# A change to a kernel

A Trainium2 kernel in raw Bass. Each change is traced through the code before it is run; then its result is given, and at the end why.

## The inputs

From the reference program:

~~~python
kernel_name = 'mk_flamingo_gated_d1_seqx_r8_f01f62'
~~~

The reference program's inputs, by name, type and shape:

~~~text
x: float32 [4, 256, 256]
fside_BxS2xS2_0: float32 [4, 256, 256]
ctx_1024: float32 [4, 256, 128]
g_xattn: float32 [1]
g_ffn: float32 [1]
L0_ffn_expert_wealth: float32 [8]
L0_ffn_conf_W: float32 [8, 256]
L0_ffn_conf_b: float32 [8]
L0_ffn_base_gate: float32 [256, 896]
L0_ffn_base_up: float32 [256, 896]
L0_ffn_base_down: float32 [896, 256]
L0_ffn_gate_A: float32 [8, 256, 64]
L0_ffn_gate_B: float32 [8, 64, 896]
L0_ffn_up_A: float32 [8, 256, 64]
L0_ffn_up_B: float32 [8, 64, 896]
L0_ffn_down_A: float32 [8, 896, 64]
L0_ffn_down_B: float32 [8, 64, 256]
~~~

## The kernel

This version passes the check below. Parts that the changes do not touch are left out, as marked.

~~~python
from contextlib import ExitStack
import concourse.bass as bass
from concourse import mybir
ALU = mybir.AluOpType
ACT = mybir.ActivationFunctionType
F32 = mybir.dt.float32
F32R = mybir.dt.float32r
I32 = mybir.dt.int32
U32 = mybir.dt.uint32
BF16 = mybir.dt.bfloat16
AX_X = mybir.AxisListType.X
P = 128
# ... lines 13 to 17 left out
GE = 2
# ... lines 19 to 21 left out
def products_of(m):
    def split_product(outs, hi, lo, whi, wlo, first, last):
        n = len(outs)
        for i in range(n):
            m.matmul(outs[i], hi, whi[i], start=first, stop=False, skip_group_check=True)
        for i in range(n):
            m.matmul(outs[i], hi, wlo[i], start=False, stop=False, skip_group_check=True)
        for i in range(n):
            ins = m.matmul(outs[i], lo, whi[i], start=False, stop=last, skip_group_check=True)
        return ins
    return split_product
def build(nc, x, fside, ctxw, g_xattn, g_ffn, wealth, conf_W, conf_b,
          base_gate, base_up, base_down, gate_A, gate_B, up_A, up_B, down_A, down_B, xn, gun, yg, out):
    NB, S, H = x.shape
    I2 = ctxw.shape[2]
    E, _, R = gate_A.shape
    I = base_gate.shape[1]
    ER = E * R
    SCALING = 16.0 / 64.0
    TB = S // P
    NT = NB * TB
    HC, EC, IC = H // P, ER // P, I // P
    IH = I // 2
    K = 2
    NG = K * NT
    PAIRS = NG * P
    G = E // GE
# ... lines 49 to 52 left out
    LATE = 2
    assert TB == 2 and HC == 2 and I2 == P and ER == 512 and IH <= 512 and fside.shape[1] == S
    stack = ExitStack()
    with stack:
        def sem(name):
            return stack.enter_context(nc.semaphore(name))
        def sb(name, shape, dt=F32, scope=stack):
            return scope.enter_context(nc.sbuf_tensor(name, shape, dt))
# ... lines 61 to 69 left out
        WdB = sb("WdB", [P, E, H], F32R)
        RING, RW = 4, 512
        raw = sb("raw", [P, RING, RW])
# ... lines 73 to 81 left out
        WB = sb("WB", [P, 2, E, I], F32R, wb_scope)
        base_scope = ExitStack()
        Wbase_hi = sb("Wbase_hi", [P, 2, HC, I], F32R, base_scope)
        Wbase_lo = sb("Wbase_lo", [P, 2, HC, I], F32R, base_scope)
        part1 = ExitStack()
        with part1:
# ... lines 88 to 135 left out
            slot = s1("slot", [P, NG, G])
# ... lines 137 to 176 left out
        with part2:
# ... lines 178 to 180 left out
            xT_hi = s2("xT_hi", [P, HC, P], F32R)
            xT_lo = s2("xT_lo", [P, HC, P], F32R)
            xa = s2("xa", [P, 2, GE, R])
# ... lines 184 to 187 left out
            gb = s2("gb", [P, I])
            hbuf = s2("hbuf", [P, I])
            hT_hi = s2("hT_hi", [P, IC, P], F32R)
            hT_lo = s2("hT_lo", [P, IC, P], F32R)
            zb = s2("zb", [P, GE, R])
# ... lines 193 to 195 left out
            nil = raw[:, 0, 0:H]
            icount = raw[:, 2:4, :].rearrange("p a w -> p (a w)")[:, 0:NT * P].bitcast(I32)
            latet = s2("latet", [P, LATE])
            onehot = s2("onehot", [P, LATE, NT * P], F32R)
        base_scope.close()
# ... lines 201 to 208 stand in the diff
            yr = sb("yr", [P, K, NT, H], F32, part3)
            y_hi = sb("y_hi", [P, LATE, H], F32R, part3)
            y_lo = sb("y_lo", [P, LATE, H], F32R, part3)
# ... lines 212 to 215 left out
        with psum:
            pG = ps("pG", [P, 2, 512], F32, psum)
            pU = ps("pU", [P, 2, 512], F32, psum)
            pT = ps("pT", [P, 2, 512], F32, psum)
            pY = ps("pY", [P, 512], F32, psum)
            pX = ps("pX", [P, 512], F32, psum)
# ... lines 222 to 225 left out
        d_raw = [sem(f"d_raw{i}") for i in range(RING)]
        s_ident, s_identb, s_tiebreak, s_expo = sem("s_ident"), sem("s_identb"), sem("s_tiebreak"), sem("s_expo")
        s_whi, s_wlo = sem("s_whi"), sem("s_wlo")
# ... lines 229 to 238 left out
        s_made, s_copied = sem("s_made"), sem("s_copied")
# ... lines 240 to 245 left out
        s_before, s_onesb, s_iota = sem("s_before"), sem("s_onesb"), sem("s_iota")
        s_before0 = sem("s_before0")
# ... lines 248 to 254 stand in the diff
        s_xT, s_xhi, s_xlo = sem("s_xT"), sem("s_xhi"), sem("s_xlo")
        s_A, s_xac, s_xaT, s_xahi, s_xalo = sem("s_A"), sem("s_xac"), sem("s_xaT"), sem("s_xahi"), sem("s_xalo")
        s_g, s_u, s_silu, s_h = sem("s_g"), sem("s_u"), sem("s_silu"), sem("s_h")
        s_hT, s_hhi, s_hlo = sem("s_hT"), sem("s_hhi"), sem("s_hlo")
        s_Wd = sem("s_Wd")
        s_down, s_zc, s_zT, s_zhi, s_zlo, s_y, s_yc = (sem("s_down"), sem("s_zc"), sem("s_zT"), sem("s_zhi"), sem("s_zlo"),
                                                       sem("s_y"), sem("s_yc"))
        d_rows = [[sem(f"d_rows{b}_{k}") for k in range(K)] for b in range(NB)]
# ... lines 263 to 267 left out
        chunks = []
        def view(n):
            return raw[:, n % RING, :]
        def add(moves, hi, lo, width):
            chunks.append((moves, hi, lo, width))
        def add_rows(source, hi, lo):
            for i in range(2):
                cols = slice(i * IH, (i + 1) * IH)
                add([(view(len(chunks))[:, 0:IH], source[:, cols])], hi[:, cols], lo[:, cols], IH)
        for gu, w in enumerate((base_gate, base_up)):
# ... lines 278 to 284 left out
        for gu, w in enumerate((gate_B, up_B)):
            for g in range(G):
                add_rows(w[GE * g:GE * (g + 1)].rearrange("e r i -> (e r) i"), WB[:, gu, GE * g, :], WB[:, gu, GE * g + 1, :])
        CH_B = len(chunks)
# ... lines 289 to 291 left out
        CH_DA = len(chunks)
# ... lines 293 to 295 left out
        CH_1 = len(chunks)
        for c0 in range(0, IC, 2):
            c1 = min(c0 + 2, IC)
            w = (c1 - c0) * H
            add([(view(len(chunks))[:, 0:w].rearrange("p (c h) -> p c h", h=H),
                  base_down[c0 * P:c1 * P, :].rearrange("(c p) h -> p c h", p=P))],
                Wd_hi[:, c0:c1, 0:H], Wd_lo[:, c0:c1, 0:H], w)
        NCH = len(chunks)
        landed = []
        for n in range(NCH):
            landed.append((landed[n - RING] if n >= RING else 0) + 16 * len(chunks[n][0]))
        PRE = NT - 2
        def results(b, k):
            g0 = (k * NT + TB * b) * P
            return yg[g0:g0 + TB * P, :].rearrange("(t p) h -> p t h", p=P)
        def late_bank(b):
            return (pG[:, 1, :], pU[:, 1, :], pT[:, 0, :], pT[:, 1, :])[b]
# ... lines 313 to 316 left out
        def is_mixed(j):
            return isinstance(j, int) and j < G
        def at(i, n=1):
# ... lines 320 to 325 stand in the diff
            return slice(0, 4) if i == 0 else slice(4, IC)
        def h_bank(i):
# ... lines 328 to 330 left out
        def _(sp):
            xv = x.rearrange("b (j p) h -> p (b j) h", p=P)
            for b in range(NB):
                sp.dma_start(xs_all[:, 2 * b:2 * b + 2, :], xv[:, 2 * b:2 * b + 2, :]).then_inc(d_x[b], 16)
            for b in range(NB):
                sp.wait_ge(d_x[b], 16)
            for n, (moves, _, _, _) in enumerate(chunks):
                if n >= RING:
# ... lines 339 to 368 stand in the diff
            sp.wait_ge(d_y, 16 * (PT - LATE))
            for b in range(NB):
                for k in range(K):
                    sp.dma_start(yr[:, k, TB * b:TB * (b + 1), :], results(b, k)).then_inc(d_rows[b][k], 16)
            ov = out.rearrange("b (j p) h -> b p j h", p=P)
            for b in range(NB):
                sp.wait_ge(s_sum, b + 1)
                sp.dma_start(ov[b], xs_all[:, TB * b:TB * (b + 1), :]).then_inc(d_out, 16)
            sp.wait_ge(d_out, 16 * NB)
        @block.gpsimd
        def _(pool):
# ... lines 380 to 402 left out
            def split_lo(n):
                _, hi, lo, width = chunks[n]
                src = raw[:, n % RING, 0:width]
                if n >= CH_DA:
                    src = src.rearrange("p (c h) -> p c h", h=H)
                pool.wait_ge(s_whi, n + 1)
                g.tensor_tensor(lo, src, hi, ALU.subtract).then_inc(s_wlo, 1)
            lo_done = [0]
            def lo(count):
                for _ in range(count):
                    split_lo(lo_done[0])
                    lo_done[0] += 1
            pool.wait_ge(s_expo, 2)
            exponents = expo[:, :].unsqueeze(1).to_broadcast([P, HC, 2])
            def rstd_of(b):
                pool.wait_ge(s_var, b + 1)
                vs = mv[:, TB * b:TB * (b + 1), 1]
                g.tensor_scalar(vs, vs, LN_EPS, None, ALU.add).then_inc(s_eps, 1)
# ... lines 421 to 428 left out
            def rstd2_of(b):
                pool.wait_ge(s_var2, b + 1)
                vs = mv2[:, TB * b:TB * (b + 1), 1]
                g.tensor_scalar(vs, vs, LN_EPS, None, ALU.add).then_inc(s_eps2, 1)
# ... lines 433 to 437 left out
            lo(1)
            roots(0)
            lo(4)
            roots(1)
            lo(1)
            roots(2)
            rstd_of(3)
            lo(5)
            roots2(0)
            roots(3)
            lo(3)
            roots2(1)
            lo(2)
            rstd2_of(0)
            lo(2)
            roots2(2)
            lo(1)
            roots2(3)
            lo(3)
            rstd2_of(1)
            lo(1)
# ... lines 459 to 465 stand in the diff
                g.indirect_dma_start(out=xin[:, :], out_offset=None, in_=xn,
                                     in_offset=bass.IndirectOffsetOnAxis(ap=tok[:, j:j + 1], axis=0)).then_inc(d_xin, 16)
            def gather_base(j):
# ... lines 469 to 475 stand in the diff
                g.indirect_dma_start(out=yg, out_offset=bass.IndirectOffsetOnAxis(ap=dest[:, j:j + 1], axis=0),
                                     in_=yb[:, :], in_offset=None).then_inc(d_y, 16)
# ... lines 478 to 482 left out
            gather(2)
            for i in range(3):
# ... lines 485 to 491 stand in the diff
                g.iota(icount[:, :], pattern=[[1, NT * P]], base=0, channel_multiplier=0).then_inc(s_prep, 1)
                g.tensor_copy(latet[:, :], tok[:, PT - LATE:PT]).then_inc(s_prep, 1)
                pool.wait_ge(s_prep, 1)
                for i in range(LATE):
                    g.indirect_dma_start(out=yg, out_offset=bass.IndirectOffsetOnAxis(ap=dest[:, PT - LATE + i:PT - LATE + i + 1], axis=0),
                                         in_=nil[:, :], in_offset=None).then_inc(d_nil, 16)
            def late_onehot(i):
                pool.wait_ge(s_prep, 3)
                g.tensor_scalar(onehot[:, i, :], icount[:, :], latet[:, i:i + 1], None, ALU.is_equal).then_inc(s_onehot, 1)
# ... lines 501 to 512 stand in the diff
                pool.wait_ge(s_out1, TB * (b + 1))
                pool.wait_ge(s_second, b + 1)
                bt = slice(TB * b, TB * (b + 1))
                g.tensor_tensor(xs_all[:, bt, :], xs_all[:, bt, :], yr[:, 1, bt, :], ALU.add).then_inc(s_both, 1)
        @block.scalar
        def _(act):
# ... lines 519 to 525 left out
            def split(count, end=CH_1):
                for _ in range(count):
                    if done[0] >= end:
                        break
                    n = done[0]
                    _, hi, _, width = chunks[n]
                    src = raw[:, n % RING, 0:width]
                    if n >= CH_DA:
                        src = src.rearrange("p (c h) -> p c h", h=H)
                    act.wait_ge(d_raw[n % RING], landed[n])
                    a.copy(hi, src).then_inc(s_whi, 1)
                    done[0] += 1
# ... lines 538 to 563 left out
            def w_row(b):
# ... lines 565 to 567 left out
                a.copy(rowb[:, 0, :], A[4 + b][:, 0:S]).then_inc(s_wrow, 1)
            def c_row(b):
# ... lines 570 to 572 left out
                a.copy(rowb[:, 1, :], A[4 + b][:, 0:S]).then_inc(s_crow, 1)
# ... lines 574 to 587 left out
            def resid(b):
                act.wait_ge(s_x2, TB * (b + 1))
                a.copy(xs_all[:, TB * b:TB * (b + 1), :].rearrange("p t h -> p (t h)"), A[b][:, :]).then_inc(s_resid, 1)
            def x2_hi(b):
                act.wait_ge(s_x2Tp, b + 1)
                a.dma_start(xn[b * S:(b + 1) * S, :].rearrange("(t p) h -> p t h", p=P), q1[:, b, 0:2, :]).then_inc(d_xn, 16)
                a.copy(x2T_hi[:, b].rearrange("p c s -> p (c s)"), A[4 + b][:, :]).then_inc(s_x2hi, 1)
            def unit_out(u):
                t, gu, i = unit_of(u)
                act.wait_ge(s_made, u + 1)
                k = u // 2
                if u == 0:
                    act.wait_ge(s_mm1, NB)
                if k >= 3 and i == 0:
                    act.wait_ge(d_bn[k % 3], 16 * (k // 3))
                a.copy(brow[:, k % 3, i * IH:(i + 1) * IH], unit_bank(u)[:, 0:IH]).then_inc(s_copied, 1)
                if i == 1:
                    act.wait_ge(s_copied, u + 1)
                    a.dma_start(gun[t * P:(t + 1) * P, gu * I:(gu + 1) * I], brow[:, k % 3, :]).then_inc(d_bn[k % 3], 16)
# ... lines 607 to 649 left out
            split(1)
# ... lines 651 to 655 left out
            unit_out(3)
            unit_out(4)
            split(1)
            c_row(3)
            split(1)
            unit_out(5)
            resid(2)
            split(2)
            x2_hi(2)
            unit_out(6)
            split(1)
            unit_out(7)
            resid(3)
            split(1)
            x2_hi(3)
# ... lines 671 to 702 stand in the diff
                    act.wait_ge(s_xaT, j)
                if is_mixed(j):
                    for e in range(GE):
                        ins = a.activation(xa[:, :, e, :], pX[:, H:2 * H].rearrange("p (a e r) -> p a e r", a=2, e=GE)[:, :, e, :],
                                           ACT.Copy, scale=mask[:, j, e:e + 1])
                else:
                    ins = a.activation(xa[:, :, :, :], pX[:, H:H + P].rearrange("p (a r) -> p a r", a=2).unsqueeze(2).to_broadcast([P, 2, GE, R]),
                                       ACT.Copy, scale=SCALING)
                ins.then_inc(s_xac, 1)
            def xa_hi(j, first=False):
                act.wait_ge(s_xaT, j + 1)
                if not first:
                    act.wait_ge(s_g, j)
                    act.wait_ge(s_u, j)
                a.copy(xaT_hi[:, :, :].rearrange("p a q -> p (a q)"), pX[:, H:H + 2 * P]).then_inc(s_xahi, 1)
            def expert(j):
                if is_mixed(j):
                    return GE * j
                return act.value_load(eid[0:1, at(j)], min_val=0, max_val=E - 1)
            def down_A_expert(j, i, e):
                if isinstance(j, int) and j == 0:
                    act.wait_ge(s_wlo, CH_DA)
                else:
                    act.wait_ge(s_down, j)
                to, w = ((Wd_hi, WdA_hi), (Wd_lo, WdA_lo))[i]
                a.copy(to[:, :, H:down_cols(j)], w[:, :, at(e, GE if is_mixed(j) else 1), :].rearrange("p c a r -> p c (a r)")).then_inc(s_Wd, 1)
            def silu(j):
                act.wait_ge(s_gadd, j)
                a.activation(gb[:, :], gb[:, :], ACT.Silu).then_inc(s_silu, 1)
            def h_hi(j, i, first=False):
# ... lines 733 to 735 left out
                a.copy(hT_hi[:, h_chunks(i), :].rearrange("p c q -> p (c q)"), h_bank(i)).then_inc(s_hhi, 1)
# ... lines 737 to 746 left out
            def z_hi(j, first=False):
                act.wait_ge(s_zT, j + 1)
                if not first:
                    act.wait_ge(s_y, j)
                a.copy(zT_hi[:, :], z_bank(j)).then_inc(s_zhi, 1)
            def y_out(j, first=False):
                act.wait_ge(s_y, j + 1)
                if not first:
                    act.wait_ge(d_y, 16 * j)
                a.copy(yb[:, :], pY[:, 0:H]).then_inc(s_yc, 1)
            def tile(j, back2=True, back3=True, last=False):
                e = expert(j - 1)
                down_A_expert(j - 1, 0, e)
                if back2:
                    z_hi(j - 2, not back3)
                if not last:
                    x_hi(j + 1)
                h_hi(j - 1, 0, not back2)
                down_A_expert(j - 1, 1, e)
                if back2:
                    y_out(j - 2, not back3)
                h_hi(j - 1, 1)
                if not last:
                    xa_out(j + 1)
                silu(j)
# ... lines 772 to 794 stand in the diff
            def late_hi(j, source):
                i = j - (PT - LATE)
                act.wait_ge(s_y, j + 1)
# ... lines 798 to 808 left out
            z_out(PT - 1, bank=pU[:, 0, 0:R])
# ... lines 810 to 814 left out
            late_hi(PT - 1, pG[:, 0, 0:H])
        @block.vector
        def _(dve):
# ... lines 818 to 844 left out
            def x_norm(b):
                dve.wait_ge(s_rstd, b + 1)
                for t in range(TB * b, TB * (b + 1)):
                    v.tensor_scalar(q1[:, b, t % TB, :], xs_all[:, t, :], mv[:, t, 0:1], rstd[:, t:t + 1],
                                    ALU.subtract, ALU.mult).then_inc(s_xn, 1)
# ... lines 850 to 905 left out
            def x1_rows(b):
# ... lines 907 to 914 left out
                v.tensor_tensor(xv_, xv_, xs_all[:, 2 * b:2 * b + 2, :], ALU.add).then_inc(s_x1, 1)
# ... lines 916 to 922 left out
            def x1_norm(b):
                dve.wait_ge(s_rstd2, b + 1)
                for t in range(TB * b, TB * (b + 1)):
                    v.tensor_scalar(q1[:, b, t % TB, :], A[b][:, t % TB * H:(t % TB + 1) * H], mv2[:, t, 0:1], rstd2[:, t:t + 1],
                                    ALU.subtract, ALU.mult).then_inc(s_x2, 1)
            def x2_lo(b):
                dve.wait_ge(s_x2hi, b + 1)
                v.tensor_tensor(x2T_lo[:, b].rearrange("p c s -> p (c s)"), A[4 + b][:, :],
                                x2T_hi[:, b].rearrange("p c s -> p (c s)"), ALU.subtract).then_inc(s_x2lo, 1)
            def cW_out():
# ... lines 933 to 935 left out
                v.tensor_tensor(cWT_lo[:, :, :], pc, cWT_hi[:, :, :], ALU.subtract).then_inc(s_cWT, 1)
# ... lines 937 to 1001 left out
            v.tensor_tensor(bids[:, :, :], A[1][:, 0:NT * E].rearrange("p (t e) -> p t e", t=NT), row(0), ALU.add).then_inc(s_logit, 1)
# ... lines 1003 to 1006 left out
            for k in range(K):
# ... lines 1008 to 1015 left out
                else:
                    v.tensor_tensor(dif[:, :], best[:, 0, :], best[:, 1, :], ALU.subtract).then_inc(s_dif, 1)
# ... lines 1018 to 1075 left out
            v.tensor_scalar(mask[:, :, 0], sorted_[:, 2, 0:G], -SCALING, SCALING, ALU.mult, ALU.add)
            link(v.scalar_tensor_tensor(out=destf[:, :], in0=sorted_[:, 0, :], scalar=float(P), in1=sorted_[:, 1, :],
                                        op0=ALU.mult, op1=ALU.add))
            link(v.tensor_tensor(sorted_[:, 3, :], sorted_[:, 3, :], fpad[:, :], ALU.mult))
            link(v.tensor_tensor(destf[:, :], destf[:, :], fpad[:, :], ALU.add))
            link(v.tensor_tensor(destf[:, :], destf[:, :], sorted_[:, 3, :], ALU.subtract))
            link(v.tensor_copy(dest[:, :], destf[:, :]))
            v.tensor_scalar(tok[:, :], dest[:, :], NT * P - 1, None, ALU.bitwise_and).then_inc(s_plan, 1)
# ... lines 1084 to 1088 left out
            for i in range(3):
                ins = v.tensor_copy(lateb[:, :, i, :], lates[:, :, :])
                if i < 2:
                    link(ins)
# ... lines 1093 to 1098 stand in the diff
            dve.wait_ge(s_share, 3)
# ... lines 1100 to 1107 stand in the diff
                                xaT_hi[:, :, :].rearrange("p a q -> p (a q)"), ALU.subtract).then_inc(s_xalo, 1)
            def halves(ap):
                return ap.rearrange("p (a i) -> p a i", a=2)
            def g_add(j, slot):
# ... lines 1112 to 1122 stand in the diff
                v.tensor_tensor(hbuf[:, :], hbuf[:, :], gb[:, :], ALU.mult).then_inc(s_h, 1)
            def h_lo(j, i):
                dve.wait_ge(s_hhi, 2 * j + i + 1)
                v.tensor_tensor(hT_lo[:, h_chunks(i), :].rearrange("p c q -> p (c q)"), h_bank(i),
                                hT_hi[:, h_chunks(i), :].rearrange("p c q -> p (c q)"), ALU.subtract).then_inc(s_hlo, 1)
            def z_lo(j):
                dve.wait_ge(s_zhi, j + 1)
                v.tensor_tensor(zT_lo[:, :], z_bank(j), zT_hi[:, :], ALU.subtract).then_inc(s_zlo, 1)
            def tile(j, slot, back2=True, last=False):
                if back2:
                    z_lo(j - 2)
                if not last:
                    x_lo(j + 1)
                h_lo(j - 1, 0)
                g_add(j, slot)
                h_lo(j - 1, 1)
                u_add(j, slot)
                if not last:
                    xa_lo(j + 1)
                h_mul(j)
            def late_lo(n):
                _, hi, lo, width = chunks[n]
# ... lines 1145 to 1165 stand in the diff
            tile(PT - 1, (PT - 1) % 2, last=True)
            def late_lo_rows(j, source):
                i = j - (PT - LATE)
                dve.wait_ge(s_yhi, i + 1)
                v.scalar_tensor_tensor(out=y_lo[:, i, :], in0=source, scalar=latew[:, i:i + 1], in1=y_hi[:, i, :],
                                       op0=ALU.mult, op1=ALU.subtract).then_inc(s_ylo, 1)
            def first_rows(b):
                dve.wait_ge(d_rows[b][0], 16)
                for t in range(TB * b, TB * (b + 1)):
                    v.scalar_tensor_tensor(out=xs_all[:, t, :], in0=yr[:, 0, t, :], scalar=share[:, 0, t:t + 1],
                                           in1=xs_all[:, t, :], op0=ALU.mult, op1=ALU.add).then_inc(s_out1, 1)
# ... lines 1177 to 1185 left out
            late_lo_rows(PT - 1, pG[:, 0, 0:H])
            for b in range(NB):
# ... lines 1188 to 1190 left out
                v.tensor_tensor(xs_all[:, bt, :], late_bank(b)[:, :].rearrange("p (t h) -> p t h", t=TB), xs_all[:, bt, :],
                                ALU.add).then_inc(s_sum, 1)
        @block.tensor
        def _(pe):
# ... lines 1195 to 1197 left out
            split_product = products_of(m)
# ... lines 1199 to 1286 left out
            def logits(b):
# ... lines 1288 to 1290 left out
                for t in range(TB * b, TB * (b + 1)):
                    q = slice((t % TB) * P, (t % TB + 1) * P)
                    for c in range(HC):
                        ins = split_product([A[1][:, t * E:(t + 1) * E]], x2T_hi[:, b, c, q], x2T_lo[:, b, c, q],
# ... lines 1295 to 1305 stand in the diff
                if u == 0:
                    pe.wait_ge(s_resid, 1)
                if u >= 2:
                    pe.wait_ge(s_copied, u - 1)
                if u % 8 == 0:
                    pe.wait_ge(s_x2lo, b + 1)
                for c in range(HC):
                    if t == 0:
                        pe.wait_ge(s_wlo, 2 * (gu * HC + c) + i + 1)
                    ins = split_product([unit_bank(u)[:, 0:IH]], x2T_hi[:, b, c, q], x2T_lo[:, b, c, q],
                                        [Wbase_hi[:, gu, c, i * IH:(i + 1) * IH]], [Wbase_lo[:, gu, c, i * IH:(i + 1) * IH]],
                                        c == 0, c == HC - 1)
                ins.then_inc(s_made, 1)
            def base(t):
                for u in range(4 * t, 4 * t + 4):
                    unit(u)
# ... lines 1322 to 1364 left out
            unit(0)
            unit(1)
            factors2(3)
            unit(2)
            q2_T(2)
            unit(3)
# ... lines 1371 to 1373 left out
            unit(4)
# ... lines 1375 to 1378 left out
            unit(5)
            logits(1)
            x2_T(2)
            unit(6)
            unit(7)
            logits(2)
            x2_T(3)
# ... lines 1386 to 1392 stand in the diff
            pe.wait_ge(s_onesb, 1)
            CNT = NG * E
            pf = pickb[:, :, :].rearrange("p g e -> p (g e)")
            m.matmul(A[7][:, 0:CNT], beforeb[:, :], pf, start=True, stop=True)
            for d in range(1, NG):
                m.matmul(A[7][:, d * E:CNT], onesb[:, :], pf[:, 0:CNT - d * E], start=False, stop=True, skip_group_check=True)
# ... lines 1399 to 1405 stand in the diff
            for g in range(NG):
# ... lines 1407 to 1413 stand in the diff
            for g in range(NG):
                ins = m.matmul(A[6][:, 256:256 + 3 * LATE], atrow[:, g, :], lateb[:, g].rearrange("p a i -> p (a i)"),
                               start=(g == 0), stop=(g == NG - 1))
            ins.then_inc(s_latep, 1)
            def expert(j):
                if is_mixed(j):
                    return GE * j
                return pe.value_load(eid[0:1, at(j)], min_val=0, max_val=E - 1)
            def x_T(j):
                pe.wait_ge(d_xin, 16 * (j + 1))
                if not (isinstance(j, int) and j == 0):
                    pe.wait_ge(s_xalo, j)
                for c in range(HC):
                    ins = m.transpose(pX[:, c * P:(c + 1) * P], xin[:, c * P:(c + 1) * P], ident[:, :])
                ins.then_inc(s_xT, 1)
            def project_A(j, e):
# ... lines 1430 to 1439 stand in the diff
                for gu in range(2):
                    ins = m.transpose(pX[:, H + gu * P:H + (gu + 1) * P], xa[:, gu].rearrange("p e r -> p (e r)"), ident[:, :])
                ins.then_inc(s_xaT, 1)
            def expand_B(j, gu, i, e, first=False):
                if i == 0:
# ... lines 1445 to 1460 stand in the diff
                    ins = m.matmul(to, x_lo, wsl, start=False, stop=True, skip_group_check=True)
                if i == 1:
                    ins.then_inc((s_g, s_u)[gu], 1)
            def h_T(j, i, first=False):
                if i == 0:
                    pe.wait_ge(s_h, j + 1)
                if not first:
                    pe.wait_ge(s_hlo, 2 * j - 1 + i)
                for c in range(IC)[h_chunks(i)]:
                    ins = m.transpose(pT[:, i, (c % 4) * P:(c % 4 + 1) * P], hbuf[:, c * P:(c + 1) * P], ident[:, :])
                ins.then_inc(s_hT, 1)
            def down_products(j, chunks_, first=False):
                if chunks_[0] == 0:
                    pe.wait_ge(s_Wd, 2 * (j + 1))
                    if first:
                        pe.wait_ge(s_wlo2, NCH - CH_1)
# ... lines 1477 to 1487 left out
            def z_T(j):
                pe.wait_ge(s_zc, j + 1)
                own = isinstance(j, int) and j == PT - 1
                m.matmul(z_bank(j), zb[:, :, :].rearrange("p e r -> p (e r)"), ident[:, :], start=own, stop=own,
                         is_transpose=True, skip_group_check=True).then_inc(s_zT, 1)
            def last_down_A(e):
                pe.wait_ge(s_uadd, PT - 1)
                pe.wait_ge(s_hhi, 2 * PT)
                wsl = [w[:, :, at(e), :].rearrange("p c a r -> p c (a r)") for w in (WdA_hi, WdA_lo)]
                for i in range(2):
                    for c in range(IC):
                        m.matmul(pU[:, 0, 0:R], hT_hi[:, c, :], wsl[i][:, c, :], start=(i == 0 and c == 0), stop=False,
                                 skip_group_check=True)
                pe.wait_ge(s_hlo, 2 * PT)
                for c in range(IC):
                    ins = m.matmul(pU[:, 0, 0:R], hT_lo[:, c, :], wsl[0][:, c, :], start=False, stop=(c == IC - 1),
                                   skip_group_check=True)
                ins.then_inc(s_down, 1)
            def last_down(chunks_):
                pe.wait_ge(s_gadd, PT - 1)
                for c in chunks_:
                    split_product([pG[:, 0, 0:H]], hT_hi[:, c, :], hT_lo[:, c, :],
                                  [Wd_hi[:, c, 0:H]], [Wd_lo[:, c, 0:H]], c == 0, c == IC - 1)
# ... lines 1511 to 1517 stand in the diff
                    wsl = WdB[:, at(e), :].rearrange("p a w -> p (a w)")
                    m.matmul(to, zT_hi[:, :], wsl, start=False, stop=False, skip_group_check=True)
                    ins = m.matmul(to, zT_lo[:, :], wsl, start=False, stop=True, skip_group_check=True)
# ... lines 1521 to 1541 stand in the diff
                if not last:
# ... lines 1543 to 1566 stand in the diff
            with pe.Fori(G + 4, PT - 2, 2) as j:
                tile(j)
                tile(j + 1)
            tile(PT - 1, last=True)
# ... lines 1571 to 1573 left out
            down_B_products(PT - 2, expert(PT - 2))
            last_down_A(expert(PT - 1))
# ... lines 1576 to 1578 left out
            down_B_products(PT - 1, expert(PT - 1), pG[:, 0, 0:H])
            pe.wait_ge(s_onehot, LATE)
            for i in range(LATE):
                pe.wait_ge(s_ylo, i + 1)
                for b in range(NB):
                    for y in (y_hi, y_lo):
                        for t in range(TB):
                            q = (TB * b + t) * P
                            ins = m.matmul(late_bank(b)[:, t * H:(t + 1) * H], onehot[:, i, q:q + P], y[:, i, :],
# ... lines 1588 to 1607 left out
    for name, rows, cols in (("normed", tokens, shape[2]), ("base_products", tokens, 2 * inputs['L0_ffn_base_gate'].shape[1]),
                             ("results", pairs + 128 * tiles, shape[2])):
# ... lines 1610 to 1614 left out
~~~

## The check

Each version is built for the chip and then run in the instruction-level simulator with its race detector on. The run must end, and the outputs must be finite and agree with the reference within bounds. A version can fail by a data race, a semaphore race, a deadlock, NaN or inf, wrong values, a read of memory that it has not written, or a refusal by the build. The simulator fills memory that was never written with NaN and refuses most reads of bytes that still belong to an earlier tile.

## Change 1, to the kernel above

~~~diff
--- before.py
+++ after.py
@@ -201,8 +201,7 @@
         bin_scope = ExitStack()
         with bin_scope:
             bin_ = sb("bin", [P, 2, 2, I], F32, bin_scope)
-            turn_B = sb("turn_B", [P, 2, I], F32, bin_scope)
-            turn_dB = sb("turn_dB", [P, G, H], F32, bin_scope)
+            held_B = sb("held_B", [P, 2, 2, I], F32R, bin_scope)
         wb_scope.close()
         part3 = ExitStack()
         with part3:
@@ -248,7 +247,7 @@
         s_pickb, s_rank, s_atrow, s_attrib, s_sorted, s_plan = (sem("s_pickb"), sem("s_rank"), sem("s_atrow"), sem("s_attrib"),
                                                                sem("s_sorted"), sem("s_plan"))
         d_xin, d_y = sem("d_xin"), sem("d_y")
-        d_lower, d_turned = sem("d_lower"), sem("d_turned")
+        s_held, s_crossed, s_turned = sem("s_held"), sem("s_crossed"), sem("s_turned")
         d_bin = [sem("d_bin0"), sem("d_bin1")]
         s_gadd, s_uadd = sem("s_gadd"), sem("s_uadd")
         s_direct = sem("s_direct")
@@ -320,6 +319,13 @@
             return slice(i, i + n) if isinstance(i, int) else bass.ds(i, n)
         def down_cols(j):
             return H + (GR if is_mixed(j) else R)
+        def pair_B(g, a):
+            return WB[:, :, GE * g + a, :]
+        def pair_dB(a):
+            return WdB[:, a:E:GE, :]
+        held_dB = onehot[R:P, 0, 0:G * H].rearrange("p (g h) -> p g h", g=G)
+        x0_hi, x0_lo = hT_lo[:, 0:HC, :], hT_lo[:, HC:2 * HC, :]
+        CH_P = CH_B + 4
         def z_bank(j):
             return pX[:, 0:P] if isinstance(j, int) and j == PT - 1 else pY[:, H + GR:H + GR + P]
         def h_chunks(i):
@@ -339,30 +345,6 @@
                     sp.wait_ge(s_wlo, min(n - RING + 1, CH_1))
                 for dst, src in moves:
                     sp.dma_start(dst, src).then_inc(d_raw[n % RING], 16)
-            def lower_out(to, w):
-                sp.dma_start(to[0:R], w(0)[R:P]).then_inc(d_lower, 16)
-                sp.dma_start(to[R:P], w(1)[0:R]).then_inc(d_lower, 16)
-            def crossed_in(w, held):
-                sp.dma_start(w(0)[R:P], held[R:P]).then_inc(d_turned, 16)
-                sp.dma_start(w(1)[0:R], held[0:R]).then_inc(d_turned, 16)
-            def pair_B(g):
-                return lambda a: WB[:, :, GE * g + a, :].bitcast(F32)
-            def pair_dB(a):
-                return WdB[:, a:E:GE, :].bitcast(F32)
-            sp.wait_ge(s_wlo, CH_1)
-            sp.wait_ge(s_direct, 1)
-            lower_out(turn_dB, pair_dB)
-            for g in range(G):
-                if g:
-                    sp.wait_ge(d_turned, 32 * g)
-                lower_out(turn_B, pair_B(g))
-                sp.wait_ge(d_lower, 32 * (g + 2))
-                sp.wait_ge(s_g, g + 1)
-                sp.wait_ge(s_u, g + 1)
-                crossed_in(pair_B(g), turn_B)
-            sp.wait_ge(d_turned, 32 * G)
-            sp.wait_ge(s_y, G)
-            crossed_in(pair_dB, turn_dB)
             sp.wait_ge(s_u, PT)
             sp.wait_ge(s_g, PT)
             sp.wait_ge(d_nil, 16 * LATE)
@@ -459,7 +441,7 @@
             rstd2_of(2)
             lo(3)
             rstd2_of(3)
-            lo(11)
+            lo(CH_P - lo_done[0])
             def gather(j):
                 if j:
                     pool.wait_ge(s_xT, j)
@@ -469,7 +451,7 @@
                 if j >= 3:
                     pool.wait_ge(s_gadd, j - 2)
                     pool.wait_ge(s_uadd, j - 2)
-                g.indirect_dma_start(out=bin_[:, j % 2].rearrange("p a i -> p (a i)"), out_offset=None, in_=gun,
+                g.indirect_dma_start(out=bin_[:, (j + 1) % 2].rearrange("p a i -> p (a i)"), out_offset=None, in_=gun,
                                      in_offset=bass.IndirectOffsetOnAxis(ap=tok[:, j:j + 1], axis=0)).then_inc(d_bin[j % 2], 16)
             def scatter(j):
                 pool.wait_ge(s_yc, j + 1)
@@ -485,7 +467,13 @@
                 pool.wait_ge(d_bn[i], 16 * len(range(i, 2 * NT, 3)))
             pool.wait_ge(s_direct, 1)
             gather_base(1)
+            pool.wait_ge(s_direct, 2)
             gather_base(2)
+            def hold_B(g):
+                if g >= 2:
+                    pool.wait_ge(s_turned, g - 1)
+                nc.gpsimd.tensor_copy(held_B[R:P, g % 2], pair_B(g, 0)[R:P]).then_inc(s_held, 1)
+            hold_B(0)
             def late_rows():
                 pool.wait_ge(s_wlo2, NCH - CH_1)
                 g.memset(nil[:, :], 0.0).then_inc(s_prep, 1)
@@ -501,12 +489,17 @@
             for j in range(3, PT + 4 - LATE):
                 if j < PT:
                     gather(j)
+                if j - 2 < G:
+                    hold_B(j - 2)
                 if j >= 4:
                     scatter(j - 4)
                 if j < PT:
                     gather_base(j)
-                if j == 6:
+                if j == G + 2:
+                    g.tensor_copy(held_dB, pair_dB(0)[R:P]).then_inc(s_held, 1)
                     late_rows()
+                if j == 8:
+                    pool.wait_ge(s_turned, G + 1)
                 if 8 <= j < 8 + LATE:
                     late_onehot(j - 8)
             for b in range(NB):
@@ -671,32 +664,29 @@
             split(1)
             unit_out(8)
             unit_out(9)
-            split(2)
+            split(1)
             act.wait_ge(s_logit, 1)
             a.activation(bids[:, :, :], bids[:, :, :], ACT.Sigmoid).then_inc(s_sig, 1)
+            split(1)
             for u in range(10, 13):
                 unit_out(u)
-            for u in range(13, 18):
+            for u in range(13, 17):
                 unit_out(u)
                 split(1)
             act.wait_ge(s_dif, 1)
             a.activation(share[:, 0, :], dif[:, :], ACT.Sigmoid).then_inc(s_share, 1)
             a.activation(share[:, 1, :], dif[:, :], ACT.Sigmoid, scale=-1.0).then_inc(s_share, 1)
-            for u in range(18, 21):
-                unit_out(u)
-                split(1)
-            for u in range(21, 4 * NT - 1):
+            for u in range(17, 27):
                 unit_out(u)
             act.wait_ge(s_plan, 1)
             act.wait_ge(d_xn, 16 * NB)
             act.wait_ge(s_share, 3)
             def x_hi(j):
                 act.wait_ge(s_xT, j + 1)
-                if not (isinstance(j, int) and j == 0):
+                first = isinstance(j, int) and j == 0
+                if not first:
                     act.wait_ge(s_A, j)
-                if isinstance(j, int) and j == 1:
-                    act.wait_ge(s_direct, 1)
-                a.copy(xT_hi[:, :, :].rearrange("p c q -> p (c q)"), pX[:, 0:H]).then_inc(s_xhi, 1)
+                a.copy((x0_hi if first else xT_hi[:, :, :]).rearrange("p c q -> p (c q)"), pX[:, 0:H]).then_inc(s_xhi, 1)
             def xa_out(j):
                 act.wait_ge(s_A, j + 1)
                 if not (isinstance(j, int) and j == 0):
@@ -772,23 +762,40 @@
                 if not last:
                     xa_hi(j + 1)
                 z_out(j - 1, not back2)
+            def cross_B(g):
+                act.wait_ge(s_held, g + 1)
+                act.wait_ge(s_g, g + 1)
+                act.wait_ge(s_u, g + 1)
+                a.copy(pair_B(g, 0)[R:P], pair_B(g, 1)[0:R]).then_inc(s_crossed, 1)
             x_hi(0)
+            unit_out(27)
+            xa_out(0)
+            unit_out(28)
+            split(1)
+            xa_hi(0, first=True)
+            unit_out(29)
+            unit_out(30)
+            x_hi(1)
             unit_out(4 * NT - 1)
-            xa_out(0)
-            xa_hi(0, first=True)
+            xa_out(1)
+            split(NCH - CH_1, NCH)
+            xa_hi(1)
             a.activation(warm[:, :], gates[:, 0:1], ACT.Silu).then_inc(s_warm, 1)
-            x_hi(1)
             for i in range(3):
                 act.wait_ge(d_bn[i], 16 * len(range(i, 2 * NT, 3)))
-            act.wait_ge(s_g, 1)
+            act.wait_ge(s_direct, 1)
             a.activation(gb[:, :].rearrange("p (a i) -> p a i", a=2), pG[:, :, 0:IH], ACT.Silu).then_inc(s_silu, 1)
-            xa_out(1)
-            xa_hi(1)
-            split(NCH - CH_1, NCH)
             tile(1, back2=False)
-            tile(2, back3=False)
-            for j in range(3, G + 2):
-                tile(j)
+            cross_B(0)
+            for j in range(2, G + 2):
+                tile(j, back3=(j > 2))
+                if j < G:
+                    cross_B(j - 1)
+                if j == G - 1:
+                    cross_B(j)
+            act.wait_ge(s_held, G + 1)
+            act.wait_ge(s_y, G)
+            a.copy(pair_dB(0)[R:P], pair_dB(1)[0:R]).then_inc(s_crossed, 1)
             with act.Fori(G + 2, PT - 1) as j:
                 tile(j)
             tile(PT - 1, last=True)
@@ -1093,6 +1100,16 @@
                     link(v.tensor_tensor(lates[:, :, :], lates[:, :, :], lateb[:, :, i, :], ALU.subtract))
                 else:
                     ins.then_inc(s_lateb, 1)
+            def split_lo(n):
+                _, hi, lo, width = chunks[n]
+                src = raw[:, n % RING, 0:width]
+                if n >= CH_DA:
+                    src = src.rearrange("p (c h) -> p c h", h=H)
+                dve.wait_ge(s_whi, n + 1)
+                dve.wait_ge(s_wlo, n)
+                v.tensor_tensor(lo, src, hi, ALU.subtract).then_inc(s_wlo, 1)
+            for n in range(CH_P, CH_1 - 1):
+                split_lo(n)
             dve.wait_ge(s_latep, 1)
             v.tensor_reduce(latew[:, :], A[6][:, 256:256 + 3 * LATE].rearrange("p (a i) -> p i a", a=3), AX_X, ALU.add).then_inc(s_latew, 1)
             dve.wait_ge(s_plan, 1)
@@ -1100,8 +1117,10 @@
             dve.wait_ge(d_xn, 16 * NB)
             def x_lo(j):
                 dve.wait_ge(s_xhi, j + 1)
-                v.tensor_tensor(xT_lo[:, :, :].rearrange("p c q -> p (c q)"), pX[:, 0:H],
-                                xT_hi[:, :, :].rearrange("p c q -> p (c q)"), ALU.subtract).then_inc(s_xlo, 1)
+                first = isinstance(j, int) and j == 0
+                x_hi, x_lo_ = (x0_hi, x0_lo) if first else (xT_hi[:, :, :], xT_lo[:, :, :])
+                v.tensor_tensor(x_lo_.rearrange("p c q -> p (c q)"), pX[:, 0:H], x_hi.rearrange("p c q -> p (c q)"),
+                                ALU.subtract).then_inc(s_xlo, 1)
             def xa_lo(j):
                 dve.wait_ge(s_xahi, j + 1)
                 v.tensor_tensor(xaT_lo[:, :, :].rearrange("p a q -> p (a q)"), pX[:, H:H + 2 * P],
@@ -1112,11 +1131,11 @@
                 dve.wait_ge(s_g, j + 1)
                 dve.wait_ge(d_bin[slot], 8 * j + (0, 8)[slot])
                 dve.wait_ge(s_h, j)
-                v.tensor_tensor(halves(gb[:, :]), pG[:, :, 0:IH], halves(bin_[:, slot, 0, :]), ALU.add).then_inc(s_gadd, 1)
+                v.tensor_tensor(halves(gb[:, :]), pG[:, :, 0:IH], halves(bin_[:, 1 - slot, 0, :]), ALU.add).then_inc(s_gadd, 1)
             def u_add(j, slot):
                 dve.wait_ge(s_u, j + 1)
                 dve.wait_ge(s_hT, 2 * j)
-                v.tensor_tensor(halves(hbuf[:, :]), pU[:, :, 0:IH], halves(bin_[:, slot, 1, :]), ALU.add).then_inc(s_uadd, 1)
+                v.tensor_tensor(halves(hbuf[:, :]), pU[:, :, 0:IH], halves(bin_[:, 1 - slot, 1, :]), ALU.add).then_inc(s_uadd, 1)
             def h_mul(j):
                 dve.wait_ge(s_silu, j + 1)
                 dve.wait_ge(s_uadd, j)
@@ -1145,21 +1164,29 @@
                 dve.wait_ge(s_whi, n + 1)
                 v.tensor_tensor(lo, raw[:, n % RING, 0:width].rearrange("p (c h) -> p c h", h=H), hi, ALU.subtract).then_inc(s_wlo2, 1)
             dve.wait_ge(s_resid, NB)
+            def turn_B(g):
+                dve.wait_ge(s_crossed, g + 1)
+                v.tensor_copy(pair_B(g, 1)[0:R], held_B[R:P, g % 2]).then_inc(s_turned, 1)
             x_lo(0)
             xa_lo(0)
+            split_lo(CH_1 - 1)
             x_lo(1)
+            for n in range(CH_1, NCH):
+                late_lo(n)
+            xa_lo(1)
             for i in range(3):
                 dve.wait_ge(d_bn[i], 16 * len(range(i, 2 * NT, 3)))
-            dve.wait_ge(s_u, 1)
+            dve.wait_ge(s_direct, 2)
             dve.wait_ge(s_silu, 1)
             v.tensor_tensor(halves(hbuf[:, :]), pU[:, :, 0:IH], halves(gb[:, :]), ALU.mult).then_inc(s_h, 1)
-            xa_lo(1)
-            for n in range(CH_1, NCH):
-                late_lo(n)
-            tile(1, 1, back2=False)
-            tile(2, 0)
-            for j in range(3, G + 2):
-                tile(j, j % 2)
+            for j in range(1, G + 2):
+                tile(j, j % 2, back2=(j > 1))
+                if j < G:
+                    turn_B(j - 1)
+                if j == G - 1:
+                    turn_B(j)
+            dve.wait_ge(s_crossed, G + 1)
+            v.tensor_copy(pair_dB(1)[0:R], held_dB).then_inc(s_turned, 1)
             with dve.Fori(G + 2, PT - 2, 2) as j:
                 tile(j, 0)
                 tile(j + 1, 1)
@@ -1295,11 +1322,12 @@
                                             [cWT_hi[:, c, :]], [cWT_lo[:, c, :]], c == 0, c == HC - 1)
                 if b == NB - 1:
                     ins.then_inc(s_conf, 1)
-            def base_product(gu, c, x_hi, x_lo, last):
-                pp = (pG, pU)[gu]
-                return split_product([pp[:, i, 0:IH] for i in range(2)], x_hi, x_lo,
-                                     [Wbase_hi[:, gu, c, i * IH:(i + 1) * IH] for i in range(2)],
-                                     [Wbase_lo[:, gu, c, i * IH:(i + 1) * IH] for i in range(2)], c == 0, last)
+            def direct(gu):
+                for c in range(HC):
+                    ins = split_product([(pG, pU)[gu][:, i, 0:IH] for i in range(2)], x0_hi[:, c, :], x0_lo[:, c, :],
+                                        [Wbase_hi[:, gu, c, i * IH:(i + 1) * IH] for i in range(2)],
+                                        [Wbase_lo[:, gu, c, i * IH:(i + 1) * IH] for i in range(2)], False, c == HC - 1)
+                ins.then_inc(s_direct, 1)
             def unit(u):
                 t, gu, i = unit_of(u)
                 b, q = t // TB, slice((t % TB) * P, (t % TB + 1) * P)
@@ -1386,7 +1414,7 @@
             unit(8)
             unit(9)
             logits(3)
-            for u in range(10, 18):
+            for u in range(10, 14):
                 unit(u)
             pe.wait_ge(s_pickb, 1)
             pe.wait_ge(s_before, 2)
@@ -1399,7 +1427,7 @@
             for g in range(NG):
                 ins = m.matmul(A[7][:, CNT:CNT + E], onesb[:, :], pickb[:, g, :], start=False, stop=(g == NG - 1), skip_group_check=True)
             ins.then_inc(s_rank, 1)
-            for u in range(18, 24):
+            for u in range(14, 21):
                 unit(u)
             pe.wait_ge(s_atrow, 1)
             pe.wait_ge(s_attrib, 1)
@@ -1407,7 +1435,7 @@
                 ins = m.matmul(A[6][:, 0:4 * PT], atrow[:, g, :], attrib[:, g].rearrange("p a j -> p (a j)"),
                                start=(g == 0), stop=(g == NG - 1))
             ins.then_inc(s_sorted, 1)
-            for u in range(24, 4 * NT - 1):
+            for u in range(21, 27):
                 unit(u)
             pe.wait_ge(s_plan, 1)
             pe.wait_ge(s_lateb, 1)
@@ -1430,10 +1458,11 @@
                 pe.wait_ge(s_xlo, j + 1)
                 n = GE if is_mixed(j) else 1
                 to = pX[:, H:H + n * P].rearrange("p (a r) -> p a r", a=2)
+                x_hi, x_lo = (x0_hi, x0_lo) if isinstance(j, int) and j == 0 else (xT_hi, xT_lo)
                 for c in range(HC):
                     wsl = [w[:, c].rearrange("p a g (b r) -> p a (g b) r", b=GE)[:, :, at(e, n), :].rearrange("p a b r -> p a (b r)")
                            for w in (WA_hi, WA_lo)]
-                    ins = split_product([to], xT_hi[:, c, :], xT_lo[:, c, :], [wsl[0]], [wsl[1]], c == 0, c == HC - 1)
+                    ins = split_product([to], x_hi[:, c, :], x_lo[:, c, :], [wsl[0]], [wsl[1]], c == 0, c == HC - 1)
                 ins.then_inc(s_A, 1)
             def xa_T(j):
                 pe.wait_ge(s_xac, j + 1)
@@ -1445,16 +1474,17 @@
                     pe.wait_ge(s_xalo, j + 1)
                     if first:
                         pe.wait_ge(s_wlo, CH_B)
+                        pe.wait_ge(s_copied, 4 * NT - 1)
                     elif isinstance(j, int) and j == 1:
                         pe.wait_ge((s_silu, s_h)[gu], 1)
                     else:
                         pe.wait_ge((s_gadd, s_uadd)[gu], j - 1)
                     if isinstance(j, int) and j == G:
-                        pe.wait_ge(d_turned, 32 * G)
+                        pe.wait_ge(s_turned, G)
                 to, cols = (pG, pU)[gu][:, i, 0:IH], slice(i * IH, (i + 1) * IH)
                 x_hi, x_lo = xaT_hi[:, gu, :], xaT_lo[:, gu, :]
                 if is_mixed(j):
-                    ins = split_product([to], x_hi, x_lo, [WB[:, gu, e, cols]], [WB[:, gu, e + 1, cols]], not first, True)
+                    ins = split_product([to], x_hi, x_lo, [WB[:, gu, e, cols]], [WB[:, gu, e + 1, cols]], True, not first)
                 else:
                     wsl = WB[:, gu, at(e), cols].rearrange("p a w -> p (a w)")
                     m.matmul(to, x_hi, wsl, start=True, stop=False, skip_group_check=True)
@@ -1511,7 +1541,7 @@
             def down_B_products(j, e, to=pY[:, 0:H]):
                 pe.wait_ge(s_zlo, j + 1)
                 if isinstance(j, int) and j == G:
-                    pe.wait_ge(d_turned, 32 * (G + 1))
+                    pe.wait_ge(s_turned, G + 1)
                 if is_mixed(j):
                     ins = split_product([to], zT_hi[:, :], zT_lo[:, :], [WdB[:, e, :]], [WdB[:, e + 1, :]], False, True)
                 else:
@@ -1521,21 +1551,22 @@
                 ins.then_inc(s_y, 1)
             def tile(j, back2=True, last=False):
                 e = expert(j)
+                gate_first = last or not back2
                 expand_B(j, 0, 0, e)
                 if not last:
                     x_T(j + 1)
                 if back2:
                     z_T(j - 2)
+                if gate_first:
+                    expand_B(j, 0, 1, e)
                 h_T(j - 1, 0, not back2)
-                if last:
-                    expand_B(j, 0, 1, e)
                 expand_B(j, 1, 0, e)
-                if not last:
+                if not gate_first:
                     expand_B(j, 1, 1, e)
                 h_T(j - 1, 1, not back2)
                 if back2:
                     down_B_products(j - 2, expert(j - 2))
-                expand_B(j, 1 if last else 0, 1, e)
+                expand_B(j, 1 if gate_first else 0, 1, e)
                 if not last:
                     project_A(j + 1, expert(j + 1))
                 down_products(j - 1, range(0, 3), not back2)
@@ -1543,24 +1574,23 @@
                     xa_T(j + 1)
                 down_products(j - 1, range(3, IC), not back2)
             x_T(0)
-            unit(4 * NT - 1)
+            unit(27)
             pe.wait_ge(s_wlo, CH_A)
             project_A(0, expert(0))
-            for c in range(HC):
-                base_product(1, c, xT_hi[:, c, :], xT_lo[:, c, :], False)
+            unit(28)
             xa_T(0)
+            unit(29)
+            unit(30)
+            x_T(1)
+            unit(4 * NT - 1)
+            project_A(1, expert(1))
+            for gu in range(2):
+                for i in range(2):
+                    expand_B(0, gu, i, expert(0), True)
+            xa_T(1)
             pe.wait_ge(s_copied, 4 * NT)
-            for c in range(HC):
-                ins = base_product(0, c, xT_hi[:, c, :], xT_lo[:, c, :], False)
-            ins.then_inc(s_direct, 1)
-            x_T(1)
-            e = expert(0)
-            expand_B(0, 0, 0, e, True)
-            expand_B(0, 0, 1, e, True)
-            project_A(1, expert(1))
-            expand_B(0, 1, 0, e, True)
-            expand_B(0, 1, 1, e, True)
-            xa_T(1)
+            direct(0)
+            direct(1)
             tile(1, back2=False)
             for j in range(2, G + 4):
                 tile(j)
~~~

### Trace

1. Hunks in order.
- Allocation: `turn_B`, `turn_dB` go; `held_B [P,2,2,I]` F32R comes beside `bin_`.
- Semaphores: `d_lower`, `d_turned` go; `s_held`, `s_crossed`, `s_turned` come.
- Views: `pair_B`, `pair_dB`, `held_dB` (in `onehot`), `x0_hi/x0_lo` (in `hT_lo`), `CH_P`.
- SP: the turning DMAs go.
- Pool: `lo` stops at `CH_P`; `gather_base` uses slot `(j+1)%2`; `hold_B`, `held_dB` copies; wait before `late_onehot`.
- ACT: fewer splits, units 27..31 interleaved, `cross_B`.
- DVE: `split_lo`, `x_lo(0)` into x0, `bin_[1-slot]`, `turn_B`.
- PE: `direct` after `expand_B(0)`, unit ranges moved, start/stop flags, `tile` order for j=1 and for the last tile.

2. Sizes. R=64 from SCALING, ER=512, so E=8, G=4, NT=8, H=256, 32 units. `held_dB` takes G*H=1024 elements of `onehot`'s 1024 columns, partitions 64:128. x0 takes four 128-column chunks of `hT_lo`, which has IC chunks, with IC at least 4 by `slice(4, IC)`. Both fit.

3. Where does `held_B` lie? `base_scope.close()` precedes `bin_scope`, so under stack placement `bin_` (4I words) takes `Wbase_hi` (4I words) and `held_B` takes `Wbase_lo`. Slot 0 of `bin_` is then the gate half, slot 1 the up half. `gather_base(1)` writes slot 0 after `s_direct>=1`, which `direct(0)` raises; `gather_base(2)` writes slot 1 after `s_direct>=2`; `hold_B(0)` follows the latter. The swapped slots match this aliasing, and all units precede `direct` on PE, whose matmuls complete in order. DVE reads `bin_[:, 1 - slot]` with slot=j%2, the same slot. `d_bin[1]>=16` at j=1 and `d_bin[0]>=16` at j=2 agree. Closed.

4. Turning values. Old: w0[R:P] gets w1[0:R], w1[0:R] gets old w0[R:P]. New: Pool holds w0[R:P], ACT copies w1[0:R] to w0[R:P], DVE copies the held rows to w1[0:R]. Same result. Operands are SBUF, 64 partitions starting at 0 or 64; GpSimd touches no PSUM and copies on its own partitions.

5. Turning order. Pool: hold 0, then j=3,4,5 give hold 1,2,3; j=6 gives `held_dB`, so `s_held` ends at 5=G+1. ACT `cross_B(g)` waits `s_held`, `s_g`, `s_u >= g+1`: PE has finished tile g. ACT crosses 0 after tile 1, 1 after tile 2, 2 and 3 after tile 3. DVE turns with the same schedule. `hold_B(2)` waits `s_turned 1`, `hold_B(3)` waits 2, the users of slots 0 and 1. PE `expand_B(4)` waits `s_turned 4`. No reuse is unguarded.

6. Does step 5 form a cycle? `cross_B(3)` needs `s_held 4`: Pool j=5 needs `s_xT 5`, raised by `x_T(4)` in PE tile 3, plus j=4's `s_gadd 2`. Neither needs DVE tile 4. For `held_dB`, Pool j=6 needs `s_xT 6`, `s_yc 3`, `s_gadd 4`, all from tile 4; ACT then needs `s_y 4`, from PE tile 5. DVE turns after tile 5, and PE waits `s_turned 5` in tile 6. At j=8 Pool waits `s_turned 5` before `late_onehot(0)` overwrites the held rows. Closed.

7. Flags. `split_product(..., first, last)`: for j=0, start=True, stop=False; `direct` then uses start=False and stops at c==HC-1. Each bank is opened once by `expand_B`, on all 128 partitions and the same IH columns, so `direct` accumulates (the Trainium skill's PSUM page: a matmul without first_mm adds where the bit is set). Other mixed tiles get start=True and stop=True, as before. Silu waits `s_direct 1`, the DVE product `s_direct 2`.

8. Does `expand_B(0)` overwrite an uncopied unit? The wait is `s_copied 31`, so unit 31 may still be uncopied. `unit_bank` is left out. Unit 0 waits `s_resid 1`, which points to A[0], probably pG bank 0, for even units; A[1] holds logits during units 5 to 9, so odd units are elsewhere. Unit 1 adds no resid wait, and unit 0's `s_x2lo 1` frees A[4], probably pT bank 0. Unit 31 would lie there, and `s_copied 32` stands before `direct` and the first `h_T`. The printed lines fit, but do not prove it.

9. Hi/lo chunks and ring. `s_wlo` now has two incrementers, but DVE waits `s_wlo>=n` before each, so they are chained. The old Pool calls printed sum to 26+11=37. With 8 base, 4 A and 16 B chunks CH_B=28 and CH_P=32; with CH_1=37, IC=7 gives 7 down-A and 2 down-B chunks. DVE takes 32..35, then 36 later.

10. Could the ring lock? Chunk 36 loads only at `s_wlo>=33`, DVE's `split_lo(32)`, which follows the sort on PE. PE `unit(19)` before the sort needs `unit_out(17)`. If ACT tried hi(36) before `unit_out(17)`, a cycle would close. ACT has six splits there and one after `unit_out(28)`. With 30 done earlier, these are 30..35 then 36: hi(35) needs only `s_wlo 32`, all from Pool. The earlier count is partly left out; the deferred last split is the first past this limit. Six against the old ten is possible because `split` breaks at CH_1.

11. ACT/PE opening. PE: x_T(0), 27, project 0, 28, xa_T(0), 29, 30, x_T(1), 31. `unit(27)` needs `s_copied 26`, `unit(29)` 28, `unit(31)` 30; ACT supplies out 26 beforehand, out 27 before xa_out(0), out 28 before xa_hi(0), out 29 before x_hi(1). `x_T(1)` needs `s_xalo 1`; DVE gives it before `split_lo(36)`. `xa_hi(1)` needs `s_g 1` and `s_u 1`, raised before `xa_T(1)`. PE's early `s_pickb` wait after unit 13 depends on the sigmoid, which ACT does before out 10. No cycle.

12. x0 lifetime. `project_A(0)` and `direct` read it; `h_lo(0,·)` overwrites it after `s_hhi`, which follows `h_T(0)`, later on PE than `direct`. Does `hT_lo` alias a live part-1 buffer such as `brow`? `brow` is 3I words and gb+hbuf+hT_hi are also 3I words, so a `brow` starting at `gb` would end just before `hT_lo`. Its declaration, and that of `x2T`, are left out; this remains a risk.

13. Last parts. PE tile 1's gate-first order needs `s_silu`, `s_xalo 2` and, for `x_T(2)`, `d_xin` 48 before `h_T(0)` waits `s_h 1`. `late_lo` runs after ACT's late split, which precedes `xa_hi(1)`; DVE has it before `xa_lo(1)`. SP's final yr load still waits `s_u` and `s_g` PT, behind all turns. Closed.

14. Weighing. No printed line gives a failure. The riskiest new access is `expand_B(0)` over the unit banks, closed by `s_copied >= 31` if odd units sit outside pG/pU. Next are the hidden split count and the bytes under `hT_lo`. All counts that can be formed agree with the new limits, so a pass is forecast.

Verdict before the run: it passes the check (chance of passing: 73 in 100).

### Result

The version failed with a data race.

~~~text
RaceCondition: Serialization hazard (Pool instruction with Q7 core 4 reading SBUF partitions 64-79 then Pool instruction with Q7 core 0 reading SBUF partitions 64-79): the earlier instruction completes at semaphore $200 >= 48 and engine Pool has only waited for $200 >= 32 when the current instruction issues; two Q7 cores both reading, or both writing, the same 16 SBUF partitions at the same time can corrupt data and hang the Pool engine (seen on trn2 hardware). Make the Pool engine wait for the earlier instruction's completion before it issues the current one.
Earlier instruction:
I-315 :  PL DMACopy out=[dt.float32@xin_set:[[256, 128], [1, 256]]] in=[dt.float32@normed_set:[[256, 1024], [1, 256]], dt.int32@tok_set+2:[[19, 128], [1, 1]], R[Pool_last_index_313]] queue=qPoolDynamic mode=Copy oob_is_err=True cce_op=AluOpType.bypass single_packet=False ant_dge_precooked=False  update:S[d_xin]+=16
Current instruction:
I-327 :  PL TensorCopy out=[dt.float32r@held_B_set+229376:[[3584, 64], [1, 1792]]] in=[dt.float32r@WB_set+917504:[[14336, 64], [7168, 2], [1, 896]]]  update:S[s_held]++1
~~~

## Trying a fix

The earlier instruction is `gather(2)`: it reads column 2 of `tok` on 128 partitions, so core 4 reads partitions 64-79, and it completes at `d_xin` 48. Pool knows only 32, through `s_xT` 2. The current instruction is `hold_B(0)`. Cores count from the operand's start partition, so slicing `[R:P]` gives core 0 partitions 64-79. That slice is the fault, and step 4's claim that GpSimd copies on its own partitions is wrong. Neighbouring gathers, scatters and the `held_dB` copy meet the same hazard in either order. A repair must align the cores or wait around every such copy. Copying all 128 partitions makes core k serve partitions 16k onward in both kinds, without new waits; DVE still reads only rows `R:P`.

~~~diff
--- before.py
+++ after.py
@@ -324,5 +324,5 @@
         def pair_dB(a):
             return WdB[:, a:E:GE, :]
-        held_dB = onehot[R:P, 0, 0:G * H].rearrange("p (g h) -> p g h", g=G)
+        held_dB = onehot[:, 0, 0:G * H].rearrange("p (g h) -> p g h", g=G)
         x0_hi, x0_lo = hT_lo[:, 0:HC, :], hT_lo[:, HC:2 * HC, :]
         CH_P = CH_B + 4
@@ -473,5 +473,5 @@
                 if g >= 2:
                     pool.wait_ge(s_turned, g - 1)
-                nc.gpsimd.tensor_copy(held_B[R:P, g % 2], pair_B(g, 0)[R:P]).then_inc(s_held, 1)
+                nc.gpsimd.tensor_copy(held_B[:, g % 2], pair_B(g, 0)).then_inc(s_held, 1)
             hold_B(0)
             def late_rows():
@@ -497,5 +497,5 @@
                     gather_base(j)
                 if j == G + 2:
-                    g.tensor_copy(held_dB, pair_dB(0)[R:P]).then_inc(s_held, 1)
+                    g.tensor_copy(held_dB, pair_dB(0)).then_inc(s_held, 1)
                     late_rows()
                 if j == 8:
@@ -1187,5 +1187,5 @@
                     turn_B(j)
             dve.wait_ge(s_crossed, G + 1)
-            v.tensor_copy(pair_dB(1)[0:R], held_dB).then_inc(s_turned, 1)
+            v.tensor_copy(pair_dB(1)[0:R], held_dB[R:P]).then_inc(s_turned, 1)
             with dve.Fori(G + 2, PT - 2, 2) as j:
                 tile(j, 0)
~~~

Every Pool copy for the turn now starts at partition 0, so its cores match those of the gathers and scatters. The added rows `0:R` of the sources are written weights that the turn leaves unchanged, and the added destination rows are never read before `late_onehot` overwrites them. Semaphore counts and space stay the same. The remaining risk is a second fault hidden later in the turn or in left-out lines, such as an earlier occupant of `onehot`. Chance of passing: 80 in 100.

The patched version passed the check.

The run confirms that copies starting at partition 0 pass the check; the patched version was not run on a chip. The patch cures the fault with no new wait and keeps the turn on Pool, ACT and DVE. It gives up the half-size copies: Pool also holds rows `0:R`, which nothing uses. Of these, "`late_onehot` overwrites them" is true only in `onehot`, not in `held_B`. The `held_dB` hunks were not tested alone. "A repair must align the cores or wait around every such copy" is too strict: moving the copies off Pool would also remove the hazard, as the SP DMAs before change 1 show.

## Why change 1 failed

Two Q7 cores must not both read, or both write, the same 16 SBUF partitions at once, and a Pool compute instruction counts its cores from the operand's start partition. The Trainium skill's GPSIMD page states that consecutive Pool instructions are no barrier between the cores. The hazard is real on trn2. The kernel before change 1 turned the rows by SP DMAs, which set no Pool core to work.

The trace in hindsight. Step 4 went wrong where it said that GpSimd "copies on its own partitions"; that it touches no PSUM is true. It noted operands "starting at 0 or 64" but did not map the cores from that start.

Step 5 then followed `s_held` and `s_turned`, which guard the held bytes, and closed with "No reuse is unguarded". It never set `hold_B(0)` beside its Pool neighbours `gather(2)`, `gather_base(1)` and `gather_base(2)`. The printed lines show those gathers incrementing `d_xin` and `d_bin`, and no wait on either between `gather(2)` and the copy. Its "PE has finished tile g" also says too much: `s_g` and `s_u` at g+1 show that the `expand_B` products of tile g are done, not that all of PE's work on tile g is, which is enough for `cross_B(g)`.

Step 14's "No printed line gives a failure" was false: the printed `hold_B` line and the gathers before it hold the fault. The step ranked the `expand_B(0)` banks and named the hidden split count and the bytes under `hT_lo` as the next risks. The patched version leaves all three unchanged and passes the check.

To carry over. When a change adds a Pool compute instruction, map its Q7 cores from the start partition of each operand. Compare them with each earlier Pool instruction, gathers included, whose completion Pool has not yet waited for, and with the Pool instructions issued after it before Pool waits for its completion. Look for two different cores that both read, or both write, the same 16 partitions.
